# A change to a kernel

A Trainium2 kernel in raw Bass. Each change is traced through the code before it is run; then its result is given, and at the end why.

## The inputs

The reference program's inputs, by name, type and shape:

~~~text
x: float32 [50000, 128]
src: int32 [25000]
dst: int32 [25000]
edge_attr_16: float32 [25000, 16]
edge_attr_64: float32 [25000, 64]
edge_weight: float32 [25000]
L0_gnn_W1: float32 [128, 128]
L0_gnn_att_src1: float32 [4, 32]
L0_gnn_att_dst1: float32 [4, 32]
L0_gnn_W_edge1: float32 [16, 128]
L0_gnn_att_edge1: float32 [4, 32]
L0_gnn_bias1: float32 [128]
L0_gnn_W2: float32 [128, 128]
L0_gnn_att_src2: float32 [4, 32]
L0_gnn_att_dst2: float32 [4, 32]
L0_gnn_W_edge2: float32 [16, 128]
L0_gnn_att_edge2: float32 [4, 32]
L0_gnn_bias2: float32 [128]
L2_gnn_Wm1: float32 [320, 128]
L2_gnn_bm1: float32 [128]
L2_gnn_Wm2: float32 [128, 128]
L2_gnn_bm2: float32 [128]
L2_gnn_Wu1: float32 [256, 128]
L2_gnn_bu1: float32 [128]
L2_gnn_Wu2: float32 [128, 128]
L2_gnn_bu2: float32 [128]
L2_gnn_gamma: float32 [128]
L2_gnn_beta: float32 [128]
L3_gnn_fc1_w: float32 [128, 128]
L3_gnn_fc1_b: float32 [128]
L3_gnn_fc2_w: float32 [128, 128]
L3_gnn_fc2_b: float32 [128]
L3_gnn_conv_w: float32 [3, 128, 128]
~~~

## The kernel

This version passes the check below. Parts that the changes do not touch are left out, as marked.

~~~python
from contextlib import ExitStack
import concourse.bass as bass
from concourse import mybir
F32 = mybir.dt.float32
I32 = mybir.dt.int32
BF16 = mybir.dt.bfloat16
U32 = mybir.dt.uint32
ALU = mybir.AluOpType
ACT = mybir.ActivationFunctionType
AX_X = mybir.AxisListType.X
N, E, D, H = 50000, 25000, 128, 4
P = 128
CH = D // H
T = -(-E // P)
EP = T * P
# ... lines 16 to 18 left out
U = 14
NB = T // U
G, S = 4, 4
# ... lines 22 to 29 left out
R = 256
# ... lines 31 to 45 left out
def phase_setup(nc, net, inp):
    sb = lambda name, shape, dt=F32: nc.alloc_sbuf_tensor(name, shape, dt)
    sem = nc.alloc_semaphore
    w = net.w
    with nc.cleanup_on_exit():
# ... lines 51 to 85 left out
        with nc.Block("setup") as block:
            @block.sync
            def _(sp):
# ... lines 89 to 119 left out
                sp.dma_start(net.EA64[E:EP, :], zeros[0:EP - E, 0:KE64]).then_inc(padded, 16)
                sp.dma_start(net.C1[EP:EP + 1, :], zeros[0:1, :]).then_inc(padded, 16)
                sp.dma_start(net.C2[EP:EP + 1, :], zeros[0:1, :]).then_inc(padded, 16)
# ... lines 123 to 155 left out
            def _(v):
# ... lines 157 to 234 left out
                nc.vector.tensor_scalar(net.first[:, :], dst[:, :], dst[:, 0:1], None, ALU.is_equal)
# ... lines 236 to 261 left out
                for j in range(2 * H + 1):
                    last = nc.vector.scalar_tensor_tensor(out=net.seg[:, j, :], in0=net.first[:, :], scalar=net.carry[:, j:j + 1],
# ... lines 264 to 344 left out
def next_heads(dst):
    return bass.AP(tensor=dst.tensor, offset=dst.offset + T, ap=[[T, P - 1], [1, 1]])
def end_of_first(nc, link, net, order, tmp):
    link(nc.vector.tensor_reduce(tmp[:, 0:1], order.first[:, :], AX_X, ALU.add))
    link(nc.vector.tensor_tensor(tmp[:, 0:1], tmp[:, 0:1], net.own_row[:, 0:1], ALU.add))
    link(nc.vector.tensor_scalar(order.first_end[:, :], tmp[:, 0:1], -float(N + 1), None, ALU.add))
def allocate(nc, net):
    sb = lambda name, shape, dt=F32: nc.alloc_sbuf_tensor(name, shape, dt)
    dram = lambda name, shape, dt=F32: nc.dram_tensor(name, shape, dt, kind="Internal").ap()
    net.w = {name: sb(f"w_{name}", [P, P]) for name in
             ("Wm1a", "Wm1b", "Wu1a", "Wm2u", "bm2u", "Wu2", "fc1", "fc2", "conv0", "conv1", "conv2", "conv_lone")}
# ... lines 356 to 358 left out
        net.w[name] = sb(f"w_{name}", [P, 1])
    for name, _ in ROW_BIASES:
        net.w[name] = sb(f"w_{name}", [P, D])
    net.parts = {name: sb(f"parts_{name}", [P, S, D], BF16) for name in ("b2", "bu2", "fc2_b", "bm1", "fc1_b_row")}
    net.b2_wide = sb("b2_wide", [P, 2, WA], BF16)
    net.ident = sb("ident", [P, P])
    net.eps = sb("eps", [P, 1])
    net.later, net.earlier, net.earlier_mask = (sb(n, [P, P]) for n in ("later", "earlier", "earlier_mask"))
    net.src, net.own_row = sb("src_cols", [P, T], I32), sb("own_row", [P, T], I32)
    net.own_idx, net.dst_idx, net.q, net.r = (sb(n, [P, T], I32) for n in
                                             ("own_idx", "dst_idx", "q", "r"))
    net.own_idx_u = sb("own_idx_u", [P, T], U32)
    net.dst, net.cont, net.ends, net.not_end, net.first, net.last, net.ew, net.dinv = (
        sb(n, [P, T]) for n in ("dst", "cont", "ends", "not_end", "first", "last", "ew", "dinv"))
    net.a_edge = sb("a_edge", [P, 2 * H, T])
    net.seg = sb("seg", [P, 2 * H + 1, T])
    net.carry = sb("carry", [P, WA])
    net.XD = dram("XD", (EP, D))
    net.J1, net.J2 = dram("J1", (EP, 5)), dram("J2", (EP, 5))
    net.TAB = dram("TAB", (R * R, 2), I32)
    net.iota_r = sb("iota_r", [P, R])
    net.ones, net.ones_b, net.above = sb("ones", [P, P]), sb("ones_b", [P, P], BF16), sb("above", [P, P], BF16)
    net.upper, net.shift = sb("upper", [P, P]), sb("shift", [P, P])
    net.s, net.home2, net.home3 = (sb(n, [P, T], I32) for n in ("s", "home2", "home3"))
    net.S = Net()
    net.S.cont, net.S.first, net.S.ew = (sb(n, [P, T]) for n in ("s_cont", "s_first", "s_ew"))
    net.S.r, net.S.q, net.S.s, net.S.own_idx = (sb(n, [P, T], I32) for n in ("s_r", "s_q", "s_s", "s_own_idx"))
    net.S.later = sb("s_later", [P, P])
    NT = N + EP
    net.first_end, net.S.first_end = sb("first_end", [P, 1], I32), sb("s_first_end", [P, 1], I32)
    net.ad, net.pself = sb("node_scores", [P, 2 * H, T]), sb("p_self", [P, H, T])
    net.T1, net.T2 = dram("T1", (N, WA)), dram("T2", (N + EP, WA))
    net.AD1, net.RG = dram("AD1", (EP, WA)), dram("RG", (EP, D))
    net.XHX, net.HD = dram("XHX", (N + 2 * EP, D)), dram("HD", (EP, D))
    net.C1, net.C2, net.C3 = dram("C1", (EP + 1, D)), dram("C2", (EP + 1, D)), dram("C3", (EP, D))
    net.PS, net.RM, net.CNT = dram("PS", (EP, D)), dram("RM", (EP, D)), dram("CNT", (T, P))
    net.X3D, net.X0D = dram("X3D", (EP, D)), dram("X0D", (EP, D))
    net.GT = [dram(f"GT{i}", (2 * EP, D)) for i in range(3)]
    net.RC = [dram(f"RC{i}", (EP, D)) for i in range(3)]
    net.EA64 = dram("EA64", (EP, KE64))
# ... lines 399 to 422 left out
                    ins.then_inc(v_step, 1)
                    v.wait_ge(v_step, steps[0])
                link(nc.vector.tensor_scalar(tmp[:, 0, :], net.own_row[:, :], -float(N), None, ALU.add))
                owner_scan(nc, link, net, tmp[:, 0:1, :], r)
                net.r_step = steps[0]
                v.wait_ge(r_carried, 1)
                owner_carry(nc, link, net, ps[:, 0:1], r)
                link(nc.vector.tensor_copy(net.r[:, :], r[:, 0, :]))
            @block.tensor
            def _(pe):
                pe.wait_ge(v_step, net.r_step)
                nc.tensor.matmul(ps[:, 0:1], net.earlier[:, :], r[:, 0:1, 0], start=True, stop=True).then_inc(r_carried, 1)
def gather_static(nc, table, index, out, arrived, columns=range(T), passed=None):
    for c in columns:
        if passed is not None:
            passed(c)
        nc.gpsimd.indirect_dma_start(out=out[:, c, :], out_offset=None, in_=table,
                                     in_offset=bass.IndirectOffsetOnAxis(ap=index[:, c:c + 1], axis=0)).then_inc(arrived, 16)
def scatter_static(nc, table, index, rows, done, columns=range(T), passed=None):
    for c in columns:
        if passed is not None:
            passed(c)
# ... lines 445 to 450 stand in the diff
        if c % each == 0 and 0 < m <= last:
            pool.wait_ge(signal, m)
    return passed
def fetch_target_rows(nc, net, pool, table, index, ring, arrived, stored, passed):
    rows = net.XD.rearrange("(p t) d -> p t d", t=T)
    def store(k):
        pool.wait_ge(arrived[k % 2], 16 * U * (k // 2 + 1))
        pool.dma_start(rows[:, k * U:(k + 1) * U, :], ring[:, k % 2, :, :]).then_inc(stored[k % 2], 16)
    for k in range(NB):
        if k >= 2:
            pool.wait_ge(stored[k % 2], 16 * (k // 2))
        for u in range(U):
            c = k * U + u
            passed(c)
            nc.gpsimd.indirect_dma_start(out=ring[:, k % 2, u, :], out_offset=None, in_=table,
                                         in_offset=bass.IndirectOffsetOnAxis(ap=index[:, c:c + 1], axis=0)).then_inc(arrived[k % 2], 16)
        if k >= 1:
            store(k - 1)
    store(NB - 1)
    for half in range(2):
        pool.wait_ge(stored[half], 16 * (NB // 2))
def pick_places(nc, v, values, weights, out, junk, picked):
# ... lines 473 to 479 left out
def phase_tables(nc, net, packed, place, src_u, dst_u, fetch, look_up):
    with nc.cleanup_on_exit():
        sb = lambda name, shape, dt=F32: nc.alloc_sbuf_tensor(f"tab_{name}", shape, dt)
        sem = lambda name: nc.alloc_semaphore(f"tab_{name}")
# ... lines 484 to 490 left out
        node_i, table = sb("node_i", [P, 2, R], I32), sb("table", [P, 2, R, 2], I32)
# ... lines 492 to 497 left out
        with nc.Block("tables") as block:
            @block.gpsimd
            def _(pool):
# ... lines 501 to 503 left out
                fetch(pool, beside(pool, d_freed, U, NB - 1))
# ... lines 505 to 508 left out
            def _(sp):
                sp.wait_ge(tabled, 1)
                sp.dma_start(net.TAB.rearrange("(h p l) k -> p h (l k)", h=2, l=R), table[:, :, :, :].rearrange("p h l k -> p h (l k)")).then_inc(stored, 16)
                sp.wait_ge(stored, 16)
            @block.vector
            def _(v):
# ... lines 515 to 552 left out
                nc.vector.tensor_copy(packed[:, :, 0], key[:, :])
                nc.vector.tensor_copy(packed[:, :, 1], net.ew[:, :])
                link(nc.vector.tensor_copy(packed[:, :, 2], net.r[:, :]))
# ... lines 556 to 577 left out
                link(nc.vector.tensor_tensor(table[:, :, :, 0], run[:, 1, :, :], node[:, :, :], ALU.add))
                link(nc.vector.tensor_scalar(has[:, :, :], cnt[:, 0, :, :], 0.0, None, ALU.is_gt))
                link(nc.vector.scalar_tensor_tensor(out=run[:, 0, :, :], in0=run[:, 0, :, :], scalar=-float(EP), in1=has[:, :, :], op0=ALU.add, op1=ALU.mult))
                nc.vector.tensor_scalar(table[:, :, :, 1], run[:, 0, :, :], float(EP), None, ALU.add).then_inc(tabled, 1)
# ... lines 582 to 587 left out
                link(nc.vector.tensor_copy(place[:, :], spot[:, :]))
# ... lines 589 to 602 left out
            def _(pe):
                for k in range(NB):
                    pe.wait_ge(s_made, k + 1)
                    for u in range(U):
                        first, last_ = k == 0 and u == 0, k == NB - 1 and u == U - 1
                        for h in range(2):
                            nc.tensor.matmul(ps[h][:, 0:R], s_high[:, k % 2, u, h * P:(h + 1) * P], s_low[:, k % 2, u, :], start=first, stop=last_)
                        last = nc.tensor.matmul(ps[4][:, 0:R], net.above[:, :], s_low[:, k % 2, u, :], start=first, stop=last_)
# ... lines 611 to 613 left out
                    for u in range(U):
                        first, last_ = k == 0 and u == 0, k == NB - 1 and u == U - 1
                        for h in range(2):
                            last = nc.tensor.matmul(ps[2 + h][:, 0:R], d_high[:, k % 2, u, h * P:(h + 1) * P], d_low[:, k % 2, u, :], start=first, stop=last_)
# ... lines 618 to 630 left out
def phase_high_digit(nc, net, items, place, on_pool):
    with nc.cleanup_on_exit():
        sb = lambda name, shape, dt=F32: nc.alloc_sbuf_tensor(f"high_{name}", shape, dt)
        sem = lambda name: nc.alloc_semaphore(f"high_{name}")
# ... lines 635 to 641 left out
        with nc.Block("high_digit") as block:
# ... lines 643 to 646 left out
            def _(v):
# ... lines 648 to 672 left out
                link(nc.vector.tensor_copy(place[:, :], spot[:, :]))
# ... lines 674 to 698 left out
        sem = lambda n_: nc.alloc_semaphore(f"{name}_{n_}")
# ... lines 700 to 704 left out
        self.sem = {n_: [sem(f"{n_}{s_}") for s_ in range(streams)] for n_ in steps}
# ... lines 706 to 711 left out
def rows_at(c, table, it, g, base=0):
    if c.unit == "nodes":
        return table[bass.ds(it * c.step + (base + g * S * P), S * P), :].rearrange("(p j) d -> p j d", j=S)
    return table[base:base + EP, :].rearrange("(p t) d -> p t d", t=T)[:, bass.ds(column_of(c, it, g), S), :]
# ... lines 716 to 721 left out
def load_rows(c, sp, name, dst, table, part, base=0):
    if part is None:
        return
    it, groups = groups_of(c, part)
    for g in groups:
        sp.dma_start(dst[g][:, :, :], rows_at(c, table, it, g, base)).then_inc(c.io[name][g], 16)
def reload_rows(c, sp, name, dst, table, part, freed, base=0, primed=0):
    if part is None:
        return
    it, groups = groups_of(c, part)
    for g in groups:
        rows = rows_at(c, table, it + 1, g, base)
        sp.wait_ge(c.sem[freed][g // c.per], at_value(c, it, g) + primed)
        sp.dma_start(dst[g][:, :, :], rows).then_inc(c.io[name][g], 16)
def store_rows(c, sp, name, table, src, part, ready, base=0, primed=0, noted=None):
    if part is None:
        return
    it, groups = groups_of(c, part)
    for g in groups:
        rows = rows_at(c, table, it, g, base)
# ... lines 742 to 757 left out
def each_group(c, engine, part, waits, f, done):
    if part is None:
        return
    it, groups = groups_of(c, part)
    for g in groups:
# ... lines 763 to 767 left out
        f(g).then_inc(c.sem[done][g // c.per], 1)
# ... lines 769 to 771 left out
    it, groups = groups_of(c, part)
# ... lines 773 to 786 left out
    it, groups = groups_of(c, part)
# ... lines 788 to 790 left out
def normalize(c, v, part, i, out, rows, done):
    if part is None:
        return
    it, groups = groups_of(c, part)
    for g in groups:
# ... lines 796 to 799 left out
        last.then_inc(c.sem[done][g // c.per], 1)
def turn_group(c, net, src, ps, width=D):
# ... lines 802 to 804 left out
def row_product(c, srcT, weight, ps, net=None, bias=None):
# ... lines 806 to 817 left out
def gat_rows_act(c, net, act, part, rows, done, waits, store):
    if part is None:
        return
    it, groups = groups_of(c, part)
    nc = c.nc
    for g in groups:
# ... lines 824 to 827 left out
        nc.scalar.activation(rows[g][:, :, D:WA], c.psA[g][:, 0:S * 2 * H].rearrange("p (j d) -> p j d", j=S), ACT.Copy
                             ).then_inc(c.sem[done][g // c.per], 1)
def scatter_stage(nc, c, name):
    return dict(places=nc.alloc_sbuf_tensor(f"{name}_places", [P, G, S], U32), copied=nc.alloc_semaphore(f"{name}_copied"),
                done=[nc.alloc_semaphore(f"{name}_done{g}") for g in range(G)], free=[nc.alloc_semaphore(f"{name}_free{s_}") for s_ in range(c.streams)])
def gather_stage(nc, name):
    return dict(places=nc.alloc_sbuf_tensor(f"{name}_places", [P, G, S], U32), copied=nc.alloc_semaphore(f"{name}_copied"))
def gather_rows(nc, pool, c, b, name, idx, table, rows, part=None, freed=None):
    it, groups = groups_of(c, part) if part is not None else (-1, range(G))
    for g in groups:
        if part is not None:
            pool.wait_ge(c.sem[freed][g // c.per], at_value(c, it, g))
        nc.gpsimd.tensor_copy(b["places"][:, g, :], idx[:, bass.ds(column_of(c, it + 1, g), S)]).then_inc(b["copied"], 1)
        pool.wait_ge(b["copied"], 1)
        pool.sem_clear(b["copied"])
        for j in range(S):
            nc.gpsimd.indirect_dma_start(
                out=rows[g][:, j, :], out_offset=None, in_=table,
                in_offset=bass.IndirectOffsetOnAxis(ap=b["places"][:, g, j:j + 1], axis=0)).then_inc(c.io[name][g], 16)
def scatter_rows(nc, pool, c, b, part, idx, out, rows, ready):
    if part is None:
        return
    it, groups = groups_of(c, part)
    for g in groups:
        pool.wait_ge(c.sem[ready][g // c.per], at_value(c, it, g) + c.per)
        nc.gpsimd.tensor_copy(b["places"][:, g, :], idx[:, bass.ds(column_of(c, it, g), S)]).then_inc(b["copied"], 1)
        pool.wait_ge(b["copied"], 1)
        pool.sem_clear(b["copied"])
        for j in range(S):
            nc.gpsimd.indirect_dma_start(
                out=out, out_offset=bass.IndirectOffsetOnAxis(ap=b["places"][:, g, j:j + 1], axis=0),
                in_=rows[g][:, j, :], in_offset=None, bounds_check=N - 1, oob_is_err=False).then_inc(b["done"][g], 16)
    for g in groups:
        pool.wait_ge(b["done"][g], it * (16 * S) + 16 * S)
        pool.sem_inc(b["free"][g // c.per], 1)
def relu_step(c, act, part, waits, dst, src, done, **kw):
    each_group(c, act, part, waits, lambda g: c.nc.scalar.activation(flat(dst[g]), src(g), ACT.Relu, **kw), done)
NG = T // S
# ... lines 866 to 875 left out
def phase_front(nc, net, inp, name, first, count, on_pool):
    w = net.w
    XR, TR, YR, MV = 8, 4, 7, 4
    with nc.cleanup_on_exit():
        sb = lambda n_, shape, dt=F32: nc.alloc_sbuf_tensor(f"{name}_{n_}", shape, dt)
        sem = lambda n_: nc.alloc_semaphore(f"{name}_{n_}")
# ... lines 882 to 884 left out
        turned_ps, xhT_ps = (nc.alloc_psum_tensor(f"{name}_ps{n_}", [P, 512], F32) for n_ in ("T", "C"))
# ... lines 886 to 890 left out
        summed, n0_made, h0_turned, h0T_made, xh1_done, h1T_made, t1_made, xh2_done, t2_made, x1_made, h1_made, x2_made = (sem(n_) for n_ in (
# ... lines 892 to 895 left out
        with nc.Block(name) as block:
# ... lines 897 to 901 left out
            def _(sp):
                def load(m):
                    if inside(m):
                        after(sp, x1_made, m, XR)
                        sp.dma_start(X[:, m % XR, :, :], node_rows(inp["x"], first + m)).then_inc(x_in[m % XR], 16)
                def store(table, rows_, ring, made, out, m):
                    if inside(m):
# ... lines 909 to 911 left out
                        sp.dma_start(node_rows(table, first + m), rows_[:, m % ring, :, :]).then_inc(out[m % ring], 16)
# ... lines 913 to 924 left out
            def _(v):
# ... lines 926 to 929 left out
                for n in range(count + 6):
# ... lines 931 to 960 left out
                    if inside(m):
                        k = m % MV
                        v.wait_ge(rooted[1], m + 1)
                        nc.vector.reciprocal(std[:, 1, k, :, 0], std[:, 1, k, :, 0]).then_inc(summed, 1)
                        v.wait_ge(summed, m + 1)
# ... lines 966 to 968 left out
            def _(act):
# ... lines 970 to 974 left out
                def rows_out(m, done, ps, rows_, outs, made):
                    act.wait_ge(done, m + 1)
# ... lines 977 to 1037 left out
class Tail:
    STEPS = NODE_GROUPS + 7
    XR, HR, X3R, MV = 8, 3, 8, 4
    def __init__(self, nc, net, out):
        self.nc, self.net, self.out = nc, net, out
        sb = lambda n_, shape, dt=F32: nc.alloc_sbuf_tensor(f"tail_{n_}", shape, dt)
        sem = lambda n_: nc.alloc_semaphore(f"tail_{n_}")
# ... lines 1045 to 1049 left out
        self.ps = {n_: nc.alloc_psum_tensor(f"tail_ps{n_}", [P, 512], F32) for n_ in ("T", "U", "Y", "F", "C1", "C2", "O")}
        self.x_in = [sem(f"x_in{k}") for k in range(self.XR)]
        self.o_out = [sem(f"o_out{k}") for k in range(self.X3R)]
        self.taken, self.rooted, self.summed, self.inverted = (sem(n_) for n_ in ("taken", "rooted", "summed", "inverted"))
# ... lines 1054 to 1062 left out
        which = [i for i in range(3) if 0 <= n - self.BEHIND[i] < NODE_GROUPS]
# ... lines 1064 to 1081 left out
    def vector_step(self, v, n, early, late):
# ... lines 1083 to 1091 left out
        def invert():
# ... lines 1093 to 1095 left out
            nc.vector.reciprocal(std[:, now, :, 0], std[:, now, :, 0]).then_inc(self.summed, 1)
            v.wait_ge(self.summed, n + 1)
# ... lines 1098 to 1205 left out
    def tensor_step(self, pe, n):
        nc, net, w, ps = self.nc, self.net, self.net.w, self.ps
        inside = lambda m: 0 <= m < NODE_GROUPS
        def turn(m, rows_, done):
            for j in range(S):
                last = nc.tensor.transpose(ps["T"][:, j * P:(j + 1) * P], rows_[:, j, :], net.ident[:, :])
            last.then_inc(done, 1)
        def columns(weight, rows_, out, done):
            nc.tensor.matmul(ps[out][:, :], w[weight][:, :], rows_, start=True, stop=True).then_inc(done, 1)
        def bias(name, out):
            nc.tensor.matmul(ps[out][:, :], net.ones_b[:, :], net.parts[name][:, :, :].rearrange("p j d -> p (j d)"), start=True, stop=False)
        def product(turned, weight, out, done):
            for j in range(S):
                last = nc.tensor.matmul(ps[out][:, j * P:(j + 1) * P], turned[:, j, :], w[weight][:, :], start=False, stop=j == S - 1)
            last.then_inc(done, 1)
# ... lines 1221 to 1227 left out
        if inside(m):
            pe.wait_ge(self.x0T_made, m + 1)
            after(pe, self.g1_made, m, 1)
            columns("conv_lone", self.rows(self.x0T, 3, m), "C1", self.c1_done)
# ... lines 1232 to 1237 left out
        if inside(m):
# ... lines 1239 to 1241 left out
            columns("conv2", self.rows(self.g2T, 2, m), "U", self.c3_done)
# ... lines 1243 to 1248 left out
        if inside(m):
# ... lines 1250 to 1252 left out
            columns("Wu1a", self.rows(self.h2T, 2, m), "U", self.u_done)
        m = n - 5
        if inside(m):
            pe.wait_ge(self.g1_made, m + 1)
            after(pe, self.g2_made, m, 1)
            columns("conv1", self.rows(self.g1T, 2, m), "C2", self.c2_done)
        m = n - 4
        if inside(m):
            pe.wait_ge(self.h3T_made, m + 1)
            after(pe, self.x0T_made, m, 1)
            columns("fc1", self.rows(self.h3T, 2, m), "F", self.x0_done)
# ... lines 1264 to 1272 left out
def phase_light_and_tail(nc, net, out):
# ... lines 1274 to 1278 left out
    with nc.cleanup_on_exit():
        tail = Tail(nc, net, out)
        sb = lambda n_, shape, dt=F32: nc.alloc_sbuf_tensor(f"light_{n_}", shape, dt)
        sem = lambda n_: nc.alloc_semaphore(f"light_{n_}")
# ... lines 1283 to 1290 left out
        rows = lambda table, g: table[0:EP, :].rearrange("(p t) d -> p t d", t=T)[:, g * S:(g + 1) * S, :]
        with nc.Block("light_and_tail") as block:
            @block.gpsimd
            def _(pool):
# ... lines 1295 to 1298 left out
                for h in range(HOPS):
                    index = s_u if h else r_u
                    for g in range(NG):
# ... lines 1302 to 1304 left out
                        for j in range(S):
                            c = g * S + j
                            nc.gpsimd.indirect_dma_start(
                                out=ring[:, n % RING, j, :], out_offset=None, in_=tables[h],
                                in_offset=bass.IndirectOffsetOnAxis(ap=index[:, c:c + 1], axis=0)).then_inc(arrived[n % RING], 16)
                    for k in range(AR):
                        pool.wait_ge(stored[k], 16 * len(range(k, (h + 1) * NG, AR)))
                    nc.gpsimd.indirect_dma_start(out=fix[h][:, :], out_offset=None, in_=tables[h + 1],
                                                 in_offset=bass.IndirectOffsetOnAxis(ap=at[:, 0:1], axis=0)).then_inc(fetched, 16)
                    pool.wait_ge(added, h + 1)
                    nc.gpsimd.indirect_dma_start(out=tables[h + 1], out_offset=bass.IndirectOffsetOnAxis(ap=at[:, 0:1], axis=0),
                                                 in_=fix[h][:, :], in_offset=None).then_inc(placed, 16)
# ... lines 1317 to 1352 left out
                            sums(k)
                    def late():
                        for k in groups[-1:]:
                            sums(k)
                        if n % HOP_STEPS == SUM_STEPS:
                            h = n // HOP_STEPS
                            v.wait_ge(fetched, 16 * h + 16)
                            v.wait_ge(carried, h + 1)
                            nc.vector.tensor_tensor(fix[h][:, :], fix[h][:, :], ps[:, 0:D], ALU.add).then_inc(added, 1)
                    tail.vector_step(v, n, early, late)
            @block.scalar
            def _(act):
                for n in range(tail.STEPS):
                    tail.scalar_step(act, n)
            @block.tensor
            def _(pe):
                for n in range(tail.STEPS):
                    if n % HOP_STEPS == SUM_STEPS:
                        h = n // HOP_STEPS
                        pe.wait_ge(chain, (h + 1) * NG * S)
                        if h:
                            pe.wait_ge(added, h)
# ... lines 1375 to 1381 stand in the diff
        packed = sb("packed", [P, T, 5])
# ... lines 1383 to 1390 stand in the diff
            xd_ring = sb("xd_ring", [P, 2, U, D])
            xd_arrived, xd_stored = ([sem(f"xd_{n_}{k}") for k in range(2)] for n_ in ("arrived", "stored"))
            phase_tables(nc, net, packed, place, src_u, dst_u,
                         lambda pool, passed: fetch_target_rows(nc, net, pool, inp["x"], dst_u, xd_ring, xd_arrived, xd_stored, passed),
                         lambda: gather_static(nc, net.TAB, src_u, got_s, looked_s, range(LOOKED_EARLY)))
        def look_up(pool, turned):
            each = S
            paced = beside(pool, turned, each, NODE_GROUPS)
            gather_static(nc, net.TAB, src_u, got_s, looked_s, range(LOOKED_EARLY, T), passed=lambda c: paced(c - LOOKED_EARLY))
            gather_static(nc, net.TAB, dst_u, got_d, looked_d, passed=lambda c: paced(T - LOOKED_EARLY + c))
            pool.wait_ge(looked_s, 16 * T)
            pool.wait_ge(looked_d, 16 * T)
            nc.gpsimd.tensor_copy(packed[:, :, 3], got_s[:, :, 0]).then_inc(filled, 1)
            nc.gpsimd.tensor_copy(q_u[:, :], got_s[:, :, 0]).then_inc(filled, 1)
            nc.gpsimd.tensor_copy(packed[:, :, 4], got_d[:, :, 1]).then_inc(filled, 1)
            pool.wait_ge(filled, 3)
        phase_front(nc, net, inp, "front", 0, NODE_GROUPS, look_up)
        with nc.cleanup_on_exit():
            Y = sb("gat1_rows", [P, T, WA])
            def fetch_sources(pool, projected):
                gather_static(nc, net.T1, src_u, Y, rows1_in, range(FETCHED_1), passed=beside(pool, projected, S, NG))
# ... lines 1412 to 1421 stand in the diff
        with nc.cleanup_on_exit():
            Y = sb("gat2_rows", [P, T, WA])
            def fetch_rows(pool, counted):
                gather_static(nc, net.T2, q_u, Y, rows2_in, range(FETCHED_2), passed=beside(pool, counted, HU // 2, T // HU))
# ... lines 1426 to 1433 stand in the diff
        phase_segments(nc, net, packed, got_s, got_d)
def phase_segments(nc, net, packed, got_s, got_d):
    s_ = net.S
    with nc.cleanup_on_exit():
        sb = lambda name, shape, dt=F32: nc.alloc_sbuf_tensor(name, shape, dt)
        tmp, ordered, got = sb("so_tmp", [P, 3, T]), sb("ordered", [P, 5, T]), sb("own_src_got", [P, 3, T], I32)
        with nc.cleanup_on_exit():
            nxt = nc.alloc_sbuf_tensor("next_src", [P, 1], F32)
            diag = nc.alloc_sbuf_tensor("so_diag", [P, P], F32)
            ps = [nc.alloc_psum_tensor(f"so_ps{i}", [P, 512], F32) for i in range(2)]
            v_step, turned = nc.alloc_semaphore("so_v_step"), nc.alloc_semaphore("so_turned")
            with nc.Block("source_segments") as block:
                @block.vector
                def _(v):
                    steps = [0]
                    def link(ins):
                        steps[0] += 1
                        ins.then_inc(v_step, 1)
                        v.wait_ge(v_step, steps[0])
                    key = ordered[:, 0, :]
                    nc.vector.tensor_copy(s_.ew[:, :], packed[:, :, 1])
                    nc.vector.tensor_copy(s_.r[:, :], packed[:, :, 2])
                    nc.vector.tensor_copy(s_.q[:, :], packed[:, :, 3])
                    nc.vector.tensor_copy(s_.s[:, :], packed[:, :, 4])
                    link(nc.vector.tensor_copy(key, packed[:, :, 0]))
# ... lines 1459 to 1461 left out
                    nc.vector.tensor_scalar(s_.first[:, :], key, key[:, 0:1], None, ALU.is_equal)
# ... lines 1463 to 1478 left out
        with nc.cleanup_on_exit():
            v_step = nc.alloc_semaphore("homes_step")
            with nc.Block("homes") as block:
                @block.vector
                def _(v):
# ... lines 1484 to 1490 left out
                    link(nc.vector.tensor_scalar(got[:, 1, :], got_s[:, :, 1], float(EP - 1), None, ALU.min))
                    nc.vector.tensor_copy(net.s[:, :], got[:, 1, :])
                    link(nc.vector.tensor_scalar(tmp[:, 0, :], got[:, 2, :], float(EP), None, ALU.is_lt))
                    link(nc.vector.tensor_tensor(tmp[:, 1, :], got[:, 2, :], net.r[:, :], ALU.subtract))
                    link(nc.vector.tensor_scalar(tmp[:, 1, :], tmp[:, 1, :], float(EP), None, ALU.add))
# ... lines 1496 to 1500 left out
                    link(nc.vector.tensor_scalar(tmp[:, 1, :], tmp[:, 1, :], -float(N + EP), None, ALU.add))
                    link(nc.vector.tensor_tensor(tmp[:, 1, :], tmp[:, 1, :], tmp[:, 0, :], ALU.mult))
                    link(nc.vector.tensor_tensor(tmp[:, 1, :], tmp[:, 1, :], got[:, 1, :], ALU.add))
                    link(nc.vector.tensor_scalar(net.home3[:, :], tmp[:, 1, :], float(EP), None, ALU.add))
def phase_own_projection(nc, net, fetch):
    w = net.w
    with nc.cleanup_on_exit():
# ... lines 1508 to 1510 left out
        with nc.Block("own_projection") as block:
# ... lines 1512 to 1532 left out
            def _(act):
                with act.Fori(0, c.iters) as it:
# ... lines 1535 to 1537 left out
                    each_group(c, act, it, [], lambda g: nc.scalar.activation(
                        net.ad[:, :, bass.ds(column_of(c, it, g), S)], c.psA[g][:, 0:S * 2 * H].rearrange("p (j k) -> p k j", j=S), ACT.Copy), "ad_made")
# ... lines 1540 to 1549 left out
def phase_attend_rows(nc, net, layer, Y, rows_in, on_pool, at_last):
# ... lines 1551 to 1553 left out
    XR, MV, OUT = 3, 4, 4
    FLAT = "p h t -> p (h t)"
    inside = lambda m: 0 <= m < NG
    rows_of = lambda table, g: table.rearrange("(p t) d -> p t d", t=T)[:, g * S:(g + 1) * S, :]
    block_of = lambda m, width: Y[:, m * S:(m + 1) * S, 0:width]
    heads = lambda rows_: rows_.rearrange("p s (h c) -> p s h c", h=H)
    with nc.cleanup_on_exit():
        sb = lambda n_, shape, dt=F32: nc.alloc_sbuf_tensor(f"{name}_{n_}", shape, dt)
        sem = lambda n_: nc.alloc_semaphore(f"{name}_{n_}")
# ... lines 1563 to 1581 left out
        else:
# ... lines 1583 to 1585 left out
            x1_made, taken, rooted, summed, inverted, h1_made, scaled, o_made = (sem(n_) for n_ in (
                "x1_made", "taken", "rooted", "summed", "inverted", "h1_made", "scaled", "o_made"))
# ... lines 1588 to 1591 left out
        xh_table = (lambda m: rows_of(net.AD1, m)) if first_layer else (lambda m: rows_of(net.T2[N:N + EP, :], m))
        value = {}
        with nc.Block(name) as block:
            @block.gpsimd
            def _(pool):
# ... lines 1597 to 1601 left out
                nc.gpsimd.indirect_dma_start(out=fix_row[:, :], out_offset=None, in_=net.RG,
                                             in_offset=bass.IndirectOffsetOnAxis(ap=at[:, 0:1], axis=0)).then_inc(fetched, 16)
                if first_layer:
                    nc.gpsimd.indirect_dma_start(out=fix_xh[:, :], out_offset=None, in_=net.AD1,
                                                 in_offset=bass.IndirectOffsetOnAxis(ap=at[:, 0:1], axis=0)).then_inc(fetched, 16)
# ... lines 1607 to 1610 left out
                    nc.gpsimd.indirect_dma_start(out=net.T2, out_offset=bass.IndirectOffsetOnAxis(ap=at_n[:, 0:1], axis=0),
                                                 in_=fix_out[:, :], in_offset=None).then_inc(placed, 16)
                    pool.wait_ge(placed, 16)
                else:
                    nc.gpsimd.indirect_dma_start(out=fix_xh[:, :], out_offset=None, in_=net.T2,
                                                 in_offset=bass.IndirectOffsetOnAxis(ap=at_n[:, 0:1], axis=0)).then_inc(fetched, 16)
                    nc.gpsimd.indirect_dma_start(out=fix_xd[:, :], out_offset=None, in_=net.XD,
                                                 in_offset=bass.IndirectOffsetOnAxis(ap=at[:, 0:1], axis=0)).then_inc(fetched, 16)
# ... lines 1619 to 1624 left out
                    nc.gpsimd.indirect_dma_start(out=net.HD, out_offset=bass.IndirectOffsetOnAxis(ap=at[:, 0:1], axis=0),
                                                 in_=fix_out[:, 0:D], in_offset=None).then_inc(placed, 16)
                    pool.wait_ge(fix_ready, 1)
                    nc.gpsimd.indirect_dma_start(out=net.XHX, out_offset=bass.IndirectOffsetOnAxis(ap=at_n[:, 0:1], axis=0),
                                                 in_=fix_xh[:, 0:D], in_offset=None).then_inc(placed, 16)
                    pool.wait_ge(placed, 32)
            @block.sync
            def _(sp):
# ... lines 1633 to 1648 left out
                for n in range(NG + 8):
# ... lines 1650 to 1655 left out
                    if first_layer:
                        m = n - 4
                        if inside(m):
                            sp.wait_ge(t2_made, m + 1)
                            sp.dma_start(rows_of(net.T2[N:N + EP, :], m), Y[:, m * S:(m + 1) * S, :]).then_inc(t2_out[m % OUT], 16)
                    else:
# ... lines 1662 to 1666 left out
                        if inside(m):
                            sp.wait_ge(o_made, m + 1)
                            sp.dma_start(rows_of(net.XHX[N:N + EP, :], m), block_of(m, D)).then_inc(xhx_out[m % OUT], 16)
# ... lines 1670 to 1673 left out
            def _(v):
# ... lines 1675 to 1708 left out
                link(nc.vector.tensor_scalar(mask[:, :], net.first[:, :], -1.0, BIG, ALU.add, ALU.mult))
# ... lines 1710 to 1730 left out
                for h in range(H):
                    last = nc.vector.scalar_tensor_tensor(out=den[:, h, :], in0=net.first[:, :], scalar=net.carry[:, h:h + 1],
# ... lines 1733 to 1776 left out
                def invert(m):
                    k = m % MV
                    v.wait_ge(rooted, m + 1)
                    nc.vector.reciprocal(std[:, k, :, 0], std[:, k, :, 0]).then_inc(summed, 1)
                    v.wait_ge(summed, m + 1)
# ... lines 1782 to 1911 left out
def phase_source_rows(nc, net, out):
# ... lines 1913 to 1918 left out
    with nc.cleanup_on_exit():
        sb = lambda n_, shape, dt=F32: nc.alloc_sbuf_tensor(f"source_{n_}", shape, dt)
        sem = lambda n_: nc.alloc_semaphore(f"source_{n_}")
# ... lines 1922 to 1928 left out
        ps = {n_: nc.alloc_psum_tensor(f"source_ps{n_}", [P, 512], F32) for n_ in ("T", "U", "Y", "F", "C1", "C2", "O", "R")}
# ... lines 1930 to 1933 left out
        taken, rooted, summed, inverted, scaled = ([sem(f"{n_}{k}") for k in range(3)] for n_ in ("taken", "rooted", "summed", "inverted", "scaled"))
# ... lines 1935 to 1944 left out
        with nc.Block("source_rows") as block:
            @block.gpsimd
            def _(pool):
# ... lines 1948 to 1950 left out
                def fetch(m):
                    if inside(m):
                        after(pool, x2_made, m, SR)
                        for j in range(S):
                            nc.gpsimd.indirect_dma_start(
                                out=xs[:, m % SR, j, :], out_offset=None, in_=net.XHX[0:N + EP, :],
                                in_offset=bass.IndirectOffsetOnAxis(ap=q_u[:, m * S + j:m * S + j + 1], axis=0)).then_inc(xs_in[m % SR], 16)
                def place(m):
                    if inside(m):
                        pool.wait_ge(o_made, m + 1)
                        for j in range(S):
                            nc.gpsimd.indirect_dma_start(
                                out=out, out_offset=bass.IndirectOffsetOnAxis(ap=own_u[:, m * S + j:m * S + j + 1], axis=0),
                                in_=x3[:, m % X3R, j, :], in_offset=None, bounds_check=N - 1, oob_is_err=False).then_inc(scattered[m % X3R], 16)
# ... lines 1965 to 1976 left out
            def _(sp):
                def load(m):
                    if inside(m):
                        after(sp, x2_made, m, CR)
                        sp.dma_start(c1[:, m % CR, :, :], rows_of(net.C1[0:EP, :], m)).then_inc(c1_in[m % CR], 16)
                        sp.dma_start(c2[:, m % CR, :, :], rows_of(net.C2[0:EP, :], m)).then_inc(c2_in[m % CR], 16)
                        sp.dma_start(c3[:, m % CR, :, :], rows_of(net.C3, m)).then_inc(c3_in[m % CR], 16)
                def store(table, t, k, made, out_, m):
                    if inside(m):
                        sp.wait_ge(made, m + 1)
                        sp.dma_start(rows_of(table, m), t[:, m % k, :, :]).then_inc(out_[m % k], 16)
# ... lines 1988 to 2000 left out
            def _(v):
# ... lines 2002 to 2005 left out
                def invert(i, m):
                    if inside(m):
                        k = m % MV
                        v.wait_ge(rooted[i], m + 1)
                        nc.vector.reciprocal(std[:, i, k, :, 0], std[:, i, k, :, 0]).then_inc(summed[i], 1)
                        v.wait_ge(summed[i], m + 1)
# ... lines 2012 to 2154 left out
            def _(pe):
                def turn(m, src_, out_, done):
                    for j in range(S):
                        last = nc.tensor.transpose(ps[out_][:, j * P:(j + 1) * P], src_[:, j, :], net.ident[:, :])
                    last.then_inc(done, 1)
                def columns(weight, rows_, out_, done):
                    nc.tensor.matmul(ps[out_][:, :], w[weight][:, :], rows_, start=True, stop=True).then_inc(done, 1)
                def bias(name, out_):
                    nc.tensor.matmul(ps[out_][:, :], net.ones_b[:, :], net.parts[name][:, :, :].rearrange(FLAT), start=True, stop=False)
                def product(turned, weight, out_, done, biased=False):
                    for j in range(S):
                        last = nc.tensor.matmul(ps[out_][:, j * P:(j + 1) * P], turned[:, j, :], w[weight][:, :], start=not biased, stop=not biased or j == S - 1)
                    last.then_inc(done, 1)
# ... lines 2168 to 2233 left out
def phase_messages(nc, net):
    w = net.w
    FIX = NG
    XR, PR, RING, KEEP, MV = 11, 6, 3, 7, 4
    wide = lambda m: 1 if m == FIX else S
    rows = lambda table, n: table[0:EP, :].rearrange("(p t) d -> p t d", t=T)[:, n * S:(n + 1) * S, :]
    with nc.cleanup_on_exit():
        sb = lambda n_, shape, dt=F32: nc.alloc_sbuf_tensor(f"msg_{n_}", shape, dt)
        sem = lambda n_: nc.alloc_semaphore(f"msg_{n_}")
# ... lines 2243 to 2257 left out
        gathered, summed, inverted = ([sem(f"{n_}{k}") for k in range(3)] for n_ in ("gathered", "summed", "inverted"))
# ... lines 2259 to 2269 left out
        with nc.Block("messages") as block:
            @block.gpsimd
            def _(pool):
# ... lines 2273 to 2276 left out
                for n in range(NG):
                    freed(pool, x3_made, n, XR)
                    for j in range(S):
                        nc.gpsimd.indirect_dma_start(
                            out=X[:, n % XR, j, :], out_offset=None, in_=net.XHX,
                            in_offset=bass.IndirectOffsetOnAxis(ap=home_u[:, n * S + j:n * S + j + 1], axis=0)).then_inc(x_in[n % XR], 16)
                    freed(pool, z_done, n, PR)
                    for j in range(S):
                        nc.gpsimd.indirect_dma_start(
                            out=PSr[:, n % PR, j, :], out_offset=None, in_=net.PS,
                            in_offset=bass.IndirectOffsetOnAxis(ap=s_u[:, n * S + j:n * S + j + 1], axis=0)).then_inc(ps_in[n % PR], 16)
                pool.wait_ge(picked, N_PICKS)
                freed(pool, x3_made, FIX, XR)
                nc.gpsimd.indirect_dma_start(out=X[:, FIX % XR, 0, :], out_offset=None, in_=net.XHX,
                                             in_offset=bass.IndirectOffsetOnAxis(ap=home_at[:, 0:1], axis=0)).then_inc(x_in[FIX % XR], 16)
                for k in range(RING):
                    pool.wait_ge(rm_out[k], 16 * slots_used(RING, k))
                nc.gpsimd.indirect_dma_start(out=fix_r[:, :], out_offset=None, in_=net.RM,
                                             in_offset=bass.IndirectOffsetOnAxis(ap=at[:, 0:1], axis=0)).then_inc(fetched, 16)
# ... lines 2296 to 2299 left out
                for made, rows_, table in ((x3_made, x3, net.X3D), (x0_made, x0, net.X0D), (g0_made, g0, net.GT[0])):
                    pool.wait_ge(made, FIX + 1)
                    nc.gpsimd.indirect_dma_start(out=table, out_offset=bass.IndirectOffsetOnAxis(ap=at[:, 0:1], axis=0),
                                                 in_=rows_[:, FIX % RING, 0, :], in_offset=None).then_inc(placed, 16)
                pool.wait_ge(placed, 48)
            @block.sync
            def _(sp):
# ... lines 2307 to 2313 left out
                def store(table, rows_, made, out, m):
                    if 0 <= m < NG:
                        sp.wait_ge(made, m + 1)
                        sp.dma_start(rows(table, m), rows_[:, m % RING, :, :]).then_inc(out[m % RING], 16)
# ... lines 2318 to 2335 left out
            def _(v):
# ... lines 2337 to 2360 left out
                def invert(i, m):
# ... lines 2362 to 2365 left out
                    nc.vector.reciprocal(std[:, i, k, 0:W, 0], std[:, i, k, 0:W, 0]).then_inc(summed[i], 1)
                    v.wait_ge(summed[i], m + 1)
# ... lines 2368 to 2503 left out
            def _(pe):
# ... lines 2505 to 2508 left out
                def turn(m, out, source, width, done):
                    for j in range(wide(m)):
                        last = nc.tensor.transpose(out[0:width, j * P:(j + 1) * P], source[:, m % source.shape[1], j, :], net.ident[:, :])
                    last.then_inc(done, 1)
# ... lines 2513 to 2583 left out
def phase_gcn(nc, net, out):
    with nc.cleanup_on_exit():
        sb = lambda name, shape, dt=F32: nc.alloc_sbuf_tensor(name, shape, dt)
        x0 = sb("gcn_x0", [P, T, D])
        index = sb("gcn_index", [P, T], U32)
# ... lines 2589 to 2592 left out
def phase_gcn_layer(nc, net, i, out, kept):
# ... lines 2594 to 2598 left out
    x0, index, at = kept["x0"], kept["index"], kept["at"]
    rows = lambda table, n: table[0:EP, :].rearrange("(p t) d -> p t d", t=T)[:, n * S:(n + 1) * S, :]
    with nc.cleanup_on_exit():
        sb = lambda n_, shape, dt=F32: nc.alloc_sbuf_tensor(f"{name}_{n_}", shape, dt)
        sem = lambda n_: nc.alloc_semaphore(f"{name}_{n_}")
# ... lines 2604 to 2623 left out
        with nc.Block(name) as block:
            @block.gpsimd
            def _(pool):
                if first_layer:
                    nc.gpsimd.tensor_copy(index[:, :], net.home3[:, :]).then_inc(copied, 1)
# ... lines 2629 to 2631 left out
                def scatter(m):
                    pool.wait_ge(o_made, m + 1)
                    for j in range(S):
                        nc.gpsimd.indirect_dma_start(
                            out=out, out_offset=bass.IndirectOffsetOnAxis(ap=net.own_idx_u[:, m * S + j:m * S + j + 1], axis=0),
                            in_=o[:, m % O, j, :], in_offset=None, bounds_check=N - 1, oob_is_err=False).then_inc(o_out[m % O], 16)
                for n in range(NG):
                    if n >= RING:
                        pool.wait_ge(chain, 1 + (n - RING + 1) * S)
                    for j in range(S):
                        nc.gpsimd.indirect_dma_start(
                            out=ring[:, n % RING, j, :], out_offset=None, in_=net.GT[i],
                            in_offset=bass.IndirectOffsetOnAxis(ap=index[:, n * S + j:n * S + j + 1], axis=0)).then_inc(arrived[n % RING], 16)
                    if first_layer and n == RING:
                        nc.gpsimd.indirect_dma_start(out=kept["x0_at"][:, :], out_offset=None, in_=net.X0D,
                                                     in_offset=bass.IndirectOffsetOnAxis(ap=at[:, 0:1], axis=0)).then_inc(x0_at_in, 16)
                    if last_layer and n == RING:
                        nc.gpsimd.indirect_dma_start(out=fix_x3[:, :], out_offset=None, in_=net.X3D,
                                                     in_offset=bass.IndirectOffsetOnAxis(ap=at[:, 0:1], axis=0)).then_inc(x3_at, 16)
# ... lines 2651 to 2657 left out
                nc.gpsimd.indirect_dma_start(out=fix_t[:, :], out_offset=None, in_=net.RC[i],
                                             in_offset=bass.IndirectOffsetOnAxis(ap=at[:, 0:1], axis=0)).then_inc(fetched, 16)
# ... lines 2660 to 2665 left out
                if last_layer:
                    nc.gpsimd.indirect_dma_start(out=out, out_offset=bass.IndirectOffsetOnAxis(ap=kept["own_at"][:, 0:1], axis=0),
                                                 in_=fix_o[:, :], in_offset=None, bounds_check=N - 1, oob_is_err=False).then_inc(placed, 16)
                else:
                    nc.gpsimd.indirect_dma_start(out=net.GT[i + 1], out_offset=bass.IndirectOffsetOnAxis(ap=at[:, 0:1], axis=0),
                                                 in_=fix_o[:, :], in_offset=None).then_inc(placed, 16)
# ... lines 2672 to 2839 left out
    net = Net()
    net.nc = nc
# ... lines 2842 to 2863 left out
~~~

## The check

Each version is built for the chip and then run in the instruction-level simulator with its race detector on. The run must end, and the outputs must be finite and agree with the reference within bounds. A version can fail by a data race, a semaphore race, a deadlock, NaN or inf, wrong values, a read of memory that it has not written, or a refusal by the build. The simulator fills memory that was never written with NaN and refuses most reads of bytes that still belong to an earlier tile.

## Change 1, to the kernel above

~~~diff
--- before.py
+++ after.py
@@ -445,6 +445,16 @@
         nc.gpsimd.indirect_dma_start(out=table, out_offset=bass.IndirectOffsetOnAxis(ap=index[:, c:c + 1], axis=0),
                                      in_=rows[:, c, :], in_offset=None, bounds_check=EP - 1, oob_is_err=False).then_inc(done, 16)
 LEAD = 2
+def move_rows(nc, pool, table, index, rows, landed, columns=range(T)):
+    for c in columns:
+        k = c // S
+        if c % S == 0 and k >= 2:
+            pool.wait_ge(landed[k % 2], 16 * S * (k // 2))
+        nc.gpsimd.indirect_dma_start(out=table, out_offset=bass.IndirectOffsetOnAxis(ap=index[:, c:c + 1], axis=0),
+                                     in_=rows[:, c, :], in_offset=None, bounds_check=EP - 1, oob_is_err=False).then_inc(landed[k % 2], 16)
+def all_moved(pool, landed):
+    for half in range(2):
+        pool.wait_ge(landed[half], 16 * S * len(range(half, NG, 2)))
 def beside(pool, signal, each, last, lead=LEAD):
     def passed(c):
         m = c // each - lead
@@ -1375,7 +1385,7 @@
                         nc.tensor.matmul(ps[:, 0:D], s_.later[:, :], acc[:, ((h + 1) * NG - 1) % AR, S - 1, :], start=True, stop=True).then_inc(carried, 1)
                     tail.tensor_step(pe, n)
 FETCHED_1, FETCHED_2, LOOKED_EARLY = 152, 112, 24
-MOVED_LATE, MOVE_LEAD = 16, 10
+MOVED_LATE = 16
 def phase_edges_and_attention(nc, net, inp):
     with nc.cleanup_on_exit():
         sb = lambda name, shape, dt=F32: nc.alloc_sbuf_tensor(name, shape, dt)
@@ -1383,8 +1393,9 @@
         place, src_u, dst_u, q_u = (sb(n_, [P, T], U32) for n_ in ("sort_place", "src_u", "dst_u", "q_u"))
         got_s, got_d = sb("got_s", [P, T, 2], I32), sb("got_d", [P, T, 2], I32)
         sem = nc.alloc_semaphore
-        looked_s, looked_d, filled, moved, turned_back, moved2, loaded2 = (sem(f"index_{n}") for n in (
-            "looked_s", "looked_d", "filled", "moved", "turned_back", "moved2", "loaded2"))
+        looked_s, looked_d, filled, turned_back, loaded2 = (sem(f"index_{n}") for n in (
+            "looked_s", "looked_d", "filled", "turned_back", "loaded2"))
+        moved, moved2 = ([sem(f"index_{n}{half}") for half in range(2)] for n in ("moved", "moved2"))
         rows1_in, rows2_in = sem("gat1_rows_in"), sem("gat2_rows_in")
         as_columns = lambda table: table.rearrange("(p t) k -> p t k", t=T)
         with nc.cleanup_on_exit():
@@ -1412,10 +1423,10 @@
             phase_own_projection(nc, net, fetch_sources)
             def fetch_rest_and_move(pool, projected):
                 gather_static(nc, net.T1, src_u, Y, rows1_in, range(FETCHED_1, T))
-                scatter_static(nc, net.J1, place, packed, moved, range(T - MOVED_LATE), passed=beside(pool, projected, S, NG, MOVE_LEAD))
+                move_rows(nc, pool, net.J1, place, packed, moved, range(T - MOVED_LATE))
             def move_rest_and_turn_back(pool):
-                scatter_static(nc, net.J1, place, packed, moved, range(T - MOVED_LATE, T))
-                pool.wait_ge(moved, 16 * T)
+                move_rows(nc, pool, net.J1, place, packed, moved, range(T - MOVED_LATE, T))
+                all_moved(pool, moved)
                 pool.dma_start(packed[:, :, :], as_columns(net.J1)).then_inc(turned_back, 16)
                 pool.wait_ge(turned_back, 16)
             phase_attend_rows(nc, net, 0, Y, rows1_in, fetch_rest_and_move, move_rest_and_turn_back)
@@ -1426,8 +1437,8 @@
             phase_high_digit(nc, net, packed, place, fetch_rows)
             def fetch_rest_move_and_turn_back(pool, summed):
                 gather_static(nc, net.T2, q_u, Y, rows2_in, range(FETCHED_2, T))
-                scatter_static(nc, net.J2, place, packed, moved2, passed=beside(pool, summed, S, NG, MOVE_LEAD))
-                pool.wait_ge(moved2, 16 * T)
+                move_rows(nc, pool, net.J2, place, packed, moved2)
+                all_moved(pool, moved2)
                 pool.dma_start(packed[:, :, :], as_columns(net.J2)).then_inc(loaded2, 16)
                 pool.wait_ge(loaded2, 16)
             phase_attend_rows(nc, net, 1, Y, rows2_in, fetch_rest_move_and_turn_back, lambda pool: None)
~~~

### Trace

1. The hunks in order.
- Hunk 1 adds `move_rows` and `all_moved`. They touch a list of two semaphores (`landed`), the DRAM table, `index` columns and `rows` columns.
- Hunk 2 drops the constant `MOVE_LEAD` and keeps `MOVED_LATE = 16`.
- Hunk 3 turns `moved` and `moved2` from single semaphores into lists of two, a net gain of two semaphores.
- Hunk 4 (layer 0) replaces two `scatter_static` calls on J1 and the wait `16 * T`. The pacing on `projected` goes.
- Hunk 5 (layer 1) does the same for J2. The pacing on `summed` goes.

2. Constants. T = ceil(25000 / 128) = 196, EP = 25088, S = 4, and NG = T // S = 49. T is exactly 49 * 4, so every group has four columns. T - MOVED_LATE = 180, which is 45 * 4, so the split falls on a group boundary and groups 0 to 44 go first, 45 to 48 later.

3. First trips of `move_rows` on J1. For c = 0 to 3, k = 0: no wait, four scatters each `.then_inc(landed[k % 2], 16)`, so `landed[0]` heads for 64. For c = 4 to 7, k = 1: `landed[1]` heads for 64. At c = 8, k = 2: `pool.wait_ge(landed[k % 2], 16 * S * (k // 2))` is `landed[0] >= 64`. Can other increments fill that value early? Only group 0 has been issued on `landed[0]`, and its whole total is 64. The Trainium skill's DMA page warns that two DMAs in flight on one semaphore can fill a partial count with mixed increments. Here the threshold equals the total of everything issued, so all four scatters have landed whichever finishes first.

4. Middle and last trips of the first call. At c = 12, k = 3, the wait is `landed[1] >= 64`, group 1 alone. At c = 88, k = 22, the wait is `landed[0] >= 704`; even groups 0 to 20 number 11, giving 704. At c = 92, k = 23, the wait is `landed[1] >= 704`; odd groups 1 to 21 number 11. At c = 176, k = 44, the wait is `landed[0] >= 1408`; even groups 0 to 42 number 22. Each wait asks for the exact issued sum.

5. Does the second call, `range(T - MOVED_LATE, T)`, continue the counts? It uses the same `moved` list, and k comes from the absolute column. At c = 180, k = 45: `landed[1] >= 64 * 22 = 1408`; odd groups 1 to 43 number 22. At c = 184, k = 46: `landed[0] >= 64 * 23`; even groups 0 to 44 number 23. At k = 47, `landed[1] >= 64 * 23`; odd 1 to 45 number 23. At k = 48, `landed[0] >= 64 * 24`; even 0 to 46 number 24. The counts continue without a gap, and no clear of these semaphores is printed between the calls.

6. `all_moved`: `len(range(0, 49, 2))` = 25, so `landed[0] >= 1600`; `len(range(1, 49, 2))` = 24, so `landed[1] >= 1536`. The sum is 3136 = 16 * 196, the same total as the old wait. Both thresholds equal the final totals, so neither hangs nor passes early. The load `pool.dma_start(packed[:, :, :], as_columns(net.J1))` follows on the same queue. It needs every J1 row written and every read of `packed` done. Queue order would not give that, by the skill's DMA page, but both full waits do.

7. Layer 1 issues all 49 groups in one call on `moved2`, a fresh pair starting at 0. The waits match steps 3 to 6, and the load from J2 is behind `all_moved(pool, moved2)`. J2 and `moved2` are not shared with layer 0.

8. What did the lost pacing order? The old `beside(pool, projected, S, NG, MOVE_LEAD)` computed m = c // 4 - 10 and waited only for m > 0, so the first wait stood at c = 44. Columns 0 to 43 of `packed` and `place` were scattered with no such wait. Could an attend-phase engine be the writer of those buffers? If it were, the first 44 columns would have been unordered already. The printed writers are elsewhere: `packed` columns 0 to 2 in `phase_tables`, 3 and 4 in `look_up` behind `pool.wait_ge(filled, 3)`, then the reload behind `turned_back`. `place` is written in `phase_tables` and again in `phase_high_digit`, each an earlier block. The late columns come from the same writers, so the scatter data needs no pacing.

9. Could the pool's following fix-up have leaned on that pacing? In layer 0 the last paced column was 179, m = 34; in layer 1 it was 195, m = 38. The gather of `net.RG` at `at` must see rows of all 49 groups, and 34 or 38 could not prove that. The lines 1597 to 1601 that should hold its own waits are left out. A setup value such as `at`, ordered only through the pacing, cannot be excluded from the printed lines, but nothing printed points to one.

10. Deadlock. The new waits depend only on scatters already issued by the same queue, with no other engine involved. Layer 0's rows come from gathers issued before `move_rows`, so engines waiting on `rows1_in` are not held up by it; removing the pacing waits only shortens the pool's dependences. At most two groups, eight scatters, are outstanding, fewer than before, so the Pool ring has less in flight.

11. Scatter against scatter. Columns of one table may be in flight together, up to eight. `place` serves as the sort place, and each group's rows go to places of their own if it is a permutation. The deciding lines for it are left out, and the old form kept more scatters in flight over the same indices, so overlap is only narrowed.

12. Names and space. `f"index_{n}{half}"` gives index_moved0, index_moved1, index_moved20, index_moved21, all distinct. `NG` is defined later in the module but read only at call time. `MOVE_LEAD` has two printed uses, both replaced. `scatter_static` remains defined. Operands of the scatter are unchanged in form: the same `rows[:, c, :]`, index `[P, 1]`, bound EP - 1. Two more semaphores against the 256 on the core, of which some are reserved: the full count cannot be formed, but growth is small. No SBUF is added.

13. Weighing. The riskiest access is the reload of `packed` from J1 after scatters counted on two semaphores; `all_moved`, with 1600 and 1536 equal to the issued totals, closes it. The remaining doubt is an unseen order that rested on the removed pacing, which the 44 unpaced columns and the partial m make unlikely. The forecast is a pass.

Verdict before the run: it passes the check (chance of passing: 88 in 100).

### Result

The version passed the check.

## Why change 1 passed

A near version failed with a semaphore race:

~~~text
SemaphoreRace: Pool (I-14120) waits for semaphore $103 index_moved >= 16, which can be met by Pool (I-14096) (incremented it to 16) and also by Pool (I-14117) (incremented it to 128): on hardware the wait may pass after either.
~~~

From that version to this one:

~~~diff
--- before.py
+++ after.py
@@ -446,10 +446,14 @@
                                      in_=rows[:, c, :], in_offset=None, bounds_check=EP - 1, oob_is_err=False).then_inc(done, 16)
 LEAD = 2
-IN_FLIGHT = 8
-def landed(pool, done, first=0):
-    def passed(c):
-        if c - first >= IN_FLIGHT:
-            pool.wait_ge(done, 16 * (c - IN_FLIGHT + 1))
-    return passed
+def move_rows(nc, pool, table, index, rows, landed, columns=range(T)):
+    for c in columns:
+        k = c // S
+        if c % S == 0 and k >= 2:
+            pool.wait_ge(landed[k % 2], 16 * S * (k // 2))
+        nc.gpsimd.indirect_dma_start(out=table, out_offset=bass.IndirectOffsetOnAxis(ap=index[:, c:c + 1], axis=0),
+                                     in_=rows[:, c, :], in_offset=None, bounds_check=EP - 1, oob_is_err=False).then_inc(landed[k % 2], 16)
+def all_moved(pool, landed):
+    for half in range(2):
+        pool.wait_ge(landed[half], 16 * S * len(range(half, NG, 2)))
 def beside(pool, signal, each, last, lead=LEAD):
     def passed(c):
@@ -1390,6 +1394,7 @@
         got_s, got_d = sb("got_s", [P, T, 2], I32), sb("got_d", [P, T, 2], I32)
         sem = nc.alloc_semaphore
-        looked_s, looked_d, filled, moved, turned_back, moved2, loaded2 = (sem(f"index_{n}") for n in (
-            "looked_s", "looked_d", "filled", "moved", "turned_back", "moved2", "loaded2"))
+        looked_s, looked_d, filled, turned_back, loaded2 = (sem(f"index_{n}") for n in (
+            "looked_s", "looked_d", "filled", "turned_back", "loaded2"))
+        moved, moved2 = ([sem(f"index_{n}{half}") for half in range(2)] for n in ("moved", "moved2"))
         rows1_in, rows2_in = sem("gat1_rows_in"), sem("gat2_rows_in")
         as_columns = lambda table: table.rearrange("(p t) k -> p t k", t=T)
@@ -1419,8 +1424,8 @@
             def fetch_rest_and_move(pool, projected):
                 gather_static(nc, net.T1, src_u, Y, rows1_in, range(FETCHED_1, T))
-                scatter_static(nc, net.J1, place, packed, moved, range(T - MOVED_LATE), passed=landed(pool, moved))
+                move_rows(nc, pool, net.J1, place, packed, moved, range(T - MOVED_LATE))
             def move_rest_and_turn_back(pool):
-                scatter_static(nc, net.J1, place, packed, moved, range(T - MOVED_LATE, T))
-                pool.wait_ge(moved, 16 * T)
+                move_rows(nc, pool, net.J1, place, packed, moved, range(T - MOVED_LATE, T))
+                all_moved(pool, moved)
                 pool.dma_start(packed[:, :, :], as_columns(net.J1)).then_inc(turned_back, 16)
                 pool.wait_ge(turned_back, 16)
@@ -1433,6 +1438,6 @@
             def fetch_rest_move_and_turn_back(pool, summed):
                 gather_static(nc, net.T2, q_u, Y, rows2_in, range(FETCHED_2, T))
-                scatter_static(nc, net.J2, place, packed, moved2, passed=landed(pool, moved2))
-                pool.wait_ge(moved2, 16 * T)
+                move_rows(nc, pool, net.J2, place, packed, moved2)
+                all_moved(pool, moved2)
                 pool.dma_start(packed[:, :, :], as_columns(net.J2)).then_inc(loaded2, 16)
                 pool.wait_ge(loaded2, 16)
~~~

The easiest place to break is the first throttle, at c = 8, where Pool waits on scatters it has itself issued. `pool.wait_ge(landed[k % 2], 16 * S * (k // 2))` asks for 64 on `landed[0]`. Only columns 0 to 3 have incremented it, 4 * 16 = 64, while columns 4 to 7 count on `landed[1]`. Each later wait likewise equals the whole sum issued so far on its semaphore, and the next group on it follows the wait.

The near version counted every scatter on one semaphore. Its `pool.wait_ge(done, 16 * (c - IN_FLIGHT + 1))` asks at c = 8 for 16 while eight scatters have been issued, 128 in all. The message shows this: `index_moved >= 16` can be met by the increment to 16 and by the one to 128. That the two are the scatters of columns 0 and 7 is likely.

The deciding rule is in the message: a wait must not be one that an increment it did not count can also meet, which is excluded when that increment is ordered after the wait or after the increments the wait counted. The Trainium skill's DMA page gives the chip's ground: DMAs on a queue are not ordered in completion, and two in flight on one semaphore can fill a partial count. The final waits, 1600 and 1536, cover all 196 scatters before `packed` is reloaded. The near version's `moved2` wait has the same form; the message names only `index_moved`.

The trace in hindsight. The forecast was right. Step 3 decided it: the threshold equals everything issued on that semaphore. Steps 4 to 6 carry this through 704, 1408, the split at column 180 and the totals 1600 and 1536; all recount. Step 9 left open whether a setup value leaned on the removed pacing, with its lines left out; the run met no such race. Step 11 rested on the left-out construction of `place`, and the run reported no overlap there. Its claim that the old form kept more scatters in flight, like "fewer than before" in step 10, is a guess: the old pacing followed `projected` or `summed` and set no bound on landings. The semaphore total left unformed in step 12 did not stop the build.

To carry over. When a queue throttles its own DMAs by waiting on their completion semaphore, check at each wait that the threshold equals the sum of all increments issued so far on that semaphore, leaving out any that are ordered after the counted ones. A smaller count otherwise needs a separate semaphore for the group still in flight.
